# A change to a kernel

A Trainium2 kernel in Tile for eight cores. Each change is traced through the code before it is run; then its result is given, and at the end why.

## The inputs

From the reference program:

~~~python
kernel_name = 'mk_adaln_ffn_d2_seqx_r8_6ee376'
~~~

The reference program's inputs, by name, type and shape, before any split over the cores:

~~~text
x: bfloat16 [32, 128, 128]
fside_BxS_0: bfloat16 [32, 128]
cond_1024: bfloat16 [32, 128]
L0_cond_coeffs: bfloat16 [3, 3, 3]
L0_ffn_Wg: bfloat16 [128, 8]
L0_ffn_bg: bfloat16 [8]
L0_ffn_W1: bfloat16 [8, 128, 256]
L0_ffn_b1: bfloat16 [8, 256]
L0_ffn_W2: bfloat16 [8, 256, 128]
L0_ffn_b2: bfloat16 [8, 128]
L1_cond_Wx: bfloat16 [128, 128]
L1_cond_Wh: bfloat16 [128, 128]
L1_cond_b: bfloat16 [128]
L1_ffn_ln_scale: bfloat16 [128]
L1_ffn_ln_bias: bfloat16 [128]
L1_ffn_gate_w: bfloat16 [8, 128]
L1_ffn_Wg: bfloat16 [8, 128, 256]
L1_ffn_Wu: bfloat16 [8, 128, 256]
L1_ffn_Wd: bfloat16 [8, 256, 128]
L1_ffn_sWg: bfloat16 [128, 256]
L1_ffn_sWu: bfloat16 [128, 256]
L1_ffn_sWd: bfloat16 [256, 128]
~~~

## The kernel

This version passes the check below.

~~~python
import numpy as np
import ml_dtypes
from concourse import mybir
F32 = mybir.dt.float32
BF = mybir.dt.bfloat16
FP16 = mybir.dt.float16
AF = mybir.ActivationFunctionType
OP = mybir.AluOpType
AX = mybir.AxisListType
E = 8
D = 128
NB = 32
W = 2 * NB
SWEEPS = 5
TOL = 2.0 ** -9
POOL_E = (4, 5)
def input_shard_spec():
    b = ("core_a", "core_b", "hbm")
    return {
        "x": (b, None, None),
        "fside_BxS_0": (b, None),
        "cond_1024": (b, None),
    }
def _bc(ap, n):
    return ap.unsqueeze(len(ap.shape)).to_broadcast(list(ap.shape) + [n])
def _top2_gates(nc, pool, pre, lg, inv_t, eps, gt, w):
    v = nc.vector
    t3 = lambda n: pool.tile([128, 2, E], F32, name=pre + n)
    t2 = lambda n: pool.tile([128, 2], F32, name=pre + n)
    z, s2, rd = t2("z"), t2("s2"), t2("rd")
    mx, d, th, sel, den, ex, es = (t3(n) for n in "mx d th sel den ex es".split())
    for r in range(2):
        v.max(out=mx[:, r, :], in_=lg[:, r, :])
    yield
    w.tensor_tensor(d[:], lg, _bc(mx[:, :, 0], E), OP.subtract)
    yield
    v.tensor_tensor(sel[:], lg, _bc(mx[:, :, 1], E), OP.is_ge)
    yield
    nc.scalar.activation(th[:], d[:], AF.Tanh, scale=0.5 * inv_t)
    yield
    w.tensor_scalar(den[:], th[:], -1.0, 1.0, OP.mult, OP.add)
    v.reciprocal(den[:], den[:])
    yield
    w.tensor_scalar(ex[:], th[:], 1.0, None, OP.add)
    w.tensor_tensor(ex[:], ex[:], den[:], OP.mult)
    yield
    w.tensor_tensor(es[:], ex[:], sel[:], OP.mult)
    yield
    v.tensor_reduce(z[:], ex[:], AX.X, OP.add)
    v.tensor_reduce(s2[:], es[:], AX.X, OP.add)
    yield
    v.scalar_tensor_tensor(rd[:], z[:], float(eps), s2[:], OP.mult, OP.add)
    v.reciprocal(rd[:], rd[:])
    yield
    w.tensor_tensor(gt, es[:], _bc(rd[:], E), OP.mult)
    yield
def kernel(tc, ins, outs):
    nc = tc.nc
    out = outs[0]
    v, s, pe, g = nc.vector, nc.scalar, nc.tensor, nc.gpsimd
    const_np = np.zeros((128, 152), ml_dtypes.bfloat16)
    const_np[:, :128] = np.eye(128)
    mask_np = np.zeros((128, 12), np.float32)
    for n in range(4):
        for a in range(3):
            for b in range(3):
                r = n * 9 + a * 3 + b
                mask_np[r, 0:4] = (a >= 1, a == 0, a == 2, a != 2)
                mask_np[r, 4:8] = (b >= 1, b == 0, b == 2, b != 2)
                mask_np[r, 8 + n] = 1
    const_np[:, 128:152] = mask_np.view(ml_dtypes.bfloat16)
    const_d = nc.inline_tensor(const_np, "constbf")
    with tc.sbuf_pool(name="const", bufs=1) as cp, tc.sbuf_pool(name="work", bufs=1) as wp, \
            tc.sbuf_pool(name="rot", bufs=3) as rp, tc.psum_pool(name="ps", bufs=1) as pp:
        def bank(i, shape=(128, 512), dt=F32, name="bk"):
            return pp.tile(list(shape), dt, name=name, tag=f"k{i}", bufs=1)
        s.preload_act_table(AF.Gelu)
        f, c = ins["fside_BxS_0"], ins["cond_1024"]
        FC = [cp.tile([36, 128], BF, name=f"FC{i}") for i in range(2)]
        nc.sync.dma_start(out=FC[1][:], in_=c[:, :].unsqueeze(1).to_broadcast([4, 9, 128]))
        CT = cp.tile([128, 152], BF, name="CT")
        nc.scalar.dma_start(out=CT[:], in_=const_d[:])
        nc.sync.dma_start(out=FC[0][:], in_=f[:, :].unsqueeze(1).to_broadcast([4, 9, 128]))
        I = CT[:, 0:128]
        mk = CT[0:36, 128:152].bitcast(F32)
        cf = cp.tile([36, 3], BF, name="cf")
        nc.gpsimd.dma_start(
            out=cf[:], in_=ins["L0_cond_coeffs"][:, :, :].rearrange("a b c -> (a b) c").unsqueeze(0).to_broadcast([4, 9, 3])
        )
        X = [cp.tile([128, 2, D], BF, name=f"X{h}") for h in range(2)]
        xv_ = [ins["x"][2 * h:2 * h + 2, :, :].flatten().rearrange("(p r d) -> p r d", p=128, r=2) for h in range(2)]
        Wx = cp.tile([128, 128], BF, name="Wx")
        Wh = cp.tile([128, 128], BF, name="Wh")
        nc.scalar.dma_start(out=X[0][:], in_=xv_[0])
        nc.scalar.dma_start(out=Wx[:], in_=ins["L1_cond_Wx"][:, :])
        dz = cp.tile([128, 512], BF, name="dz")
        v.memset(dz[:], 0.0)
        bpad = cp.tile([128, 128], BF, name="bpad")
        v.memset(bpad[:], 0.0)
        bgp = cp.tile([128, 2, E], BF, name="bgp")
        v.memset(bgp[:], 0.0)
        nc.gpsimd.dma_start(out=bpad[0:1, :], in_=ins["L1_cond_b"][:].unsqueeze(0))
        nc.gpsimd.dma_start(out=X[1][:], in_=xv_[1])
        W1 = cp.tile([128, E, 256], BF, name="W1")
        W2 = cp.tile([128, E, 2, D], BF, name="W2")
        w1v = ins["L0_ffn_W1"][:, :, :].rearrange("e d h -> d e h")
        w2v = ins["L0_ffn_W2"][:, :, :].rearrange("e (p c) d -> p e c d", c=2)
        b1r = cp.tile([8, 256], BF, name="b1r")
        b2r = cp.tile([8, D], BF, name="b2r")
        nc.sync.dma_start(out=Wh[:], in_=ins["L1_cond_Wh"][:, :])
        nc.sync.dma_start(out=W1[:, 0:4, :], in_=w1v[:, 0:4, :])
        nc.sync.dma_start(out=b1r[:], in_=ins["L0_ffn_b1"][:, :])
        nc.sync.dma_start(out=W2[:, 0:4], in_=w2v[:, 0:4])
        nc.sync.dma_start(out=W1[:, 4:8, :], in_=w1v[:, 4:8, :])
        nc.sync.dma_start(out=W2[:, 4:8], in_=w2v[:, 4:8])
        nc.sync.dma_start(out=b2r[:], in_=ins["L0_ffn_b2"][:, :])
        Wg0 = cp.tile([128, E], BF, name="Wg0")
        nc.gpsimd.dma_start(out=Wg0[:], in_=ins["L0_ffn_Wg"][:, :])
        nc.gpsimd.dma_start(out=bgp[0:1, :, :], in_=ins["L0_ffn_bg"][:].unsqueeze(0).to_broadcast([2, E]).unsqueeze(0))
        hc4 = cp.tile([4, 128], BF, name="hc4")
        nc.gpsimd.dma_start(out=hc4[:], in_=c[:, :])
        gwr = cp.tile([8, 128], BF, name="gwr")
        nc.gpsimd.dma_start(out=gwr[:], in_=ins["L1_ffn_gate_w"][:, :])
        lnr = cp.tile([2, 128], BF, name="lnr")
        nc.gpsimd.dma_start(out=lnr[0:1, :], in_=ins["L1_ffn_ln_scale"][:].unsqueeze(0))
        nc.gpsimd.dma_start(out=lnr[1:2, :], in_=ins["L1_ffn_ln_bias"][:].unsqueeze(0))
        Wg = cp.tile([128, 9, 256], BF, name="Wg")
        Wu = cp.tile([128, 9, 256], BF, name="Wu")
        Wd = cp.tile([128, 9, 2, D], BF, name="Wd")
        nc.gpsimd.dma_start(out=Wg[:, 8, :], in_=ins["L1_ffn_sWg"][:, :])
        nc.gpsimd.dma_start(out=Wu[:, 8, :], in_=ins["L1_ffn_sWu"][:, :])
        nc.gpsimd.dma_start(out=Wd[:, 8], in_=ins["L1_ffn_sWd"][:, :].rearrange("(p c) d -> p c d", c=2))
        nc.gpsimd.dma_start(out=Wg[:, 0:8, :], in_=ins["L1_ffn_Wg"][:, :, :].rearrange("e d h -> d e h"))
        nc.gpsimd.dma_start(out=Wu[:, 0:8, :], in_=ins["L1_ffn_Wu"][:, :, :].rearrange("e d h -> d e h"))
        nc.gpsimd.dma_start(out=Wd[:, 0:8], in_=ins["L1_ffn_Wd"][:, :, :].rearrange("e (p c) d -> p e c d", c=2))
        e0 = cp.tile([128, 128], BF, name="e0")
        v.memset(e0[:], 0.0)
        v.memset(e0[0:1, :], 1.0)
        ones16 = cp.tile([128, 256], BF, name="ones16")
        v.memset(ones16[:], 1.0)
        one1 = cp.tile([128, 1], F32, name="one1")
        v.memset(one1[:], 1.0)
        mh = cp.tile([128, 2], F32, name="mh")
        g.memset(mh[:], -0.5)
        m128 = cp.tile([128, 128], F32, name="m128")
        g.memset(m128[:], 1.0 / 128)
        F36 = cp.tile([36, 3, 128], BF, name="F36")
        G36 = cp.tile([36, 2, 256], BF, name="G36")
        b1T = cp.tile([128, 2, 8], F32, name="b1T")
        h0T = cp.tile([128, 4], FP16, name="h0T")
        class Half:
            pass
        a, b = Half(), Half()
        for h, z in enumerate((a, b)):
            z.h = h
            z.xT = cp.tile([128, 256], BF, name=f"xT{h}")
            z.dW = cp.tile([128, 256], BF, name=f"dW{h}")
            z.gt0 = cp.tile([128, 2, E], F32, name=f"gtA{h}")
            z.gt1 = cp.tile([128, 2, E], F32, name=f"gtB{h}")
            z.yT = cp.tile([128, 256], BF, name=f"yT{h}")
            z.xp = cp.tile([128, 256], FP16, name=f"xp{h}")
            z.H = cp.tile([128, 256], FP16, name=f"H{h}")
            z.ends = [cp.tile([128, 2, NB + 1], FP16, name=f"end{h}{i}") for i in range(2)]
            z.mine = cp.tile([128, 2, D], BF, name=f"mine{h}")
            z.oes = {}
        y1 = [wp.tile([36, 128], BF, name=f"y1{i}") for i in range(2)]
        y2 = [wp.tile([36, 128], BF, name=f"y2{i}") for i in range(2)]
        def warm(n, k=0):
            wz = bank(k, name="wz")
            for _ in range(n):
                pe.matmul(wz[:], dz[:, 0:128], dz[:], start=True, stop=True)
        def powers():
            s.activation(y1[0][:], FC[0][:], AF.Identity, scale=mk[:, 0:1], bias=mk[:, 1:2])
            s.activation(y2[0][:], FC[0][:], AF.Identity, scale=mk[:, 2:3], bias=mk[:, 3:4])
            v.tensor_scalar(y1[1][:], FC[1][:], mk[:, 4:5], mk[:, 5:6], OP.mult, OP.add)
            v.tensor_scalar(y2[1][:], FC[1][:], mk[:, 6:7], mk[:, 7:8], OP.mult, OP.add)
            gtab(0)
            gtab(1)
            for i in (2, 1, 0):
                v.scalar_tensor_tensor(F36[:, i, :], y1[0][:], cf[:, i:i + 1], y2[0][:], OP.mult, OP.mult)
        def gtab(n):
            gv = G36[:, n // 2].rearrange("p (c n q) -> p n c q", c=2, n=2)[:, n % 2]
            v.scalar_tensor_tensor(gv, y1[1][:].rearrange("p (q c) -> p c q", c=2), mk[:, 8 + n:9 + n],
                                   y2[1][:].rearrange("p (q c) -> p c q", c=2), OP.mult, OP.mult)
        def transp(z):
            wps = bank(1 + z.h, (128, 256), BF, name="wps")
            for r in range(2):
                pe.transpose(wps[:, r * 128:(r + 1) * 128], X[z.h][:, r, :], I)
            s.copy(z.xT[:], wps[:])
        def cond(z):
            h = z.h
            P01 = bank(6, (128, 2, 256), name="P01")
            P2 = bank(5, (128, 256), name="P2")
            for i in (2, 1, 0):
                pe.matmul(P2[:] if i == 2 else P01[:, i, :], F36[:, i, :], G36[:, h, :], start=True, stop=True)
            yield
            ta = wp.tile([128, 256], F32, name=f"ta{h}")
            v.tensor_tensor(ta[:], z.xT[:], P2[:], OP.mult)
            yield
            v.tensor_tensor(ta[:], ta[:], P01[:, 1, :], OP.add)
            yield
            v.tensor_tensor(ta[:], ta[:], z.xT[:], OP.mult)
            yield
            v.tensor_tensor(z.dW[:], ta[:], P01[:, 0, :], OP.add)
            yield
        def router0(z):
            h = z.h
            lp = bank(7, (128, 2, E), name="lp")
            pe.matmul(lp[:].rearrange("p r e -> p (r e)"), e0[:], bgp[:].rearrange("p r e -> p (r e)"), start=True,
                      stop=False, skip_group_check=True)
            for r in range(2):
                pe.matmul(lp[:, r, :], z.dW[:, r * 128:(r + 1) * 128], Wg0[:], start=False, stop=r == 1,
                          skip_group_check=True)
            lg = wp.tile([128, 2, E], F32, name=f"lg{h}")
            v.tensor_copy(lg[:], lp[:])
            yield
            yield from _top2_gates(nc, wp, f"a{h}", lg[:], 1.0 / 5.0, 1e-9, z.gt0[:], v)
            z.gb = wp.tile([128, 2, E], BF, name=f"gb0{h}")
            v.tensor_copy(z.gb[:], z.gt0[:])
            yield
        def gates_t(z):
            gTp = bank(2, (8, 256), name="gTp")
            for r in range(2):
                pe.matmul(gTp[:, r * 128:(r + 1) * 128], z.gb[:, r, :], I, start=True, stop=True)
            z.gT = wp.tile([8, 256], BF, name=f"gT{z.h}")
            v.tensor_copy(z.gT[:], gTp[:])
        def up0(z, e):
            z.u[e] = bank(e % 2, (128, 2, 256), name="u")
            z.hh[e] = rp.tile([128, 2, 256], BF, name="h0", tag="h0")
            for cc in range(2):
                pe.matmul(z.u[e][:, cc, :], W1[:, e, cc::2], z.dW[:], start=True, stop=True)
        def gelu0(z, e, cc):
            s.activation(z.hh[e][:, cc, :], z.u[e][:, cc, :], AF.Gelu, bias=b1T[:, cc, e:e + 1])
        def down0(z, e):
            if e >= 6:
                z.oe[e] = bank((4, 2 if z.h == 0 else 0)[e - 6], (128, 2, D), name="oe")
                dst = z.oe[e]
            else:
                if e % 2 == 0:
                    z.oe[e] = bank((3, 4, 3)[e // 2], (128, 2, 2, D), name="oe")
                dst = z.oe[e - e % 2][:, e % 2]
            hh = z.hh.pop(e)
            for r in range(2):
                for cc in range(2):
                    pe.matmul(dst[:, r, :], hh[:, cc, r * 128:(r + 1) * 128], W2[:, e, cc, :],
                              start=cc == 0, stop=cc == 1)
        def prod0(z, e):
            n = 1 if e >= 6 else 2
            z.pr[e] = rp.tile([128, n, 2, D], BF, name="pr", tag="pr")
            gv_ = z.gt0[:, :, e:e + n].rearrange("p r e -> p e r")
            src = z.oe.pop(e)[:]
            v.tensor_tensor(z.pr[e][:], src.unsqueeze(1) if n == 1 else src, _bc(gv_, D), OP.mult)
        def accum0(z, e):
            if z.yp is None:
                z.yp = bank(7, (128, 256), name="yp")
            pr = z.pr.pop(e)
            for k in range(1 if e >= 6 else 2):
                for r in range(2):
                    pe.matmul(z.yp[:, r * 128:(r + 1) * 128], pr[:, k, r, :], I, start=e + k + r == 0, stop=False,
                              skip_group_check=True)
        def experts0(z):
            z.yp, z.u, z.hh, z.oe, z.pr = None, {}, {}, {}, {}
            up0(z, 0)
            yield
            prods = ({3: (0,), 4: (2,), 6: (4,), 7: (6,)}, {4: (0,), 5: (2,), 6: (4,), 7: (6,)})[z.h]
            for e in range(E):
                gelu0(z, e, 0)
                if e + 1 < E:
                    up0(z, e + 1)
                if e == 4:
                    gates_t(z)
                if e == 6:
                    accum0(z, 0)
                    pe.matmul(z.yp[:], b2r[:], z.gT[:], start=False, stop=False, skip_group_check=True)
                if e == 7:
                    accum0(z, 2)
                yield
                gelu0(z, e, 1)
                z.u.pop(e)
                if e:
                    down0(z, e - 1)
                for p in prods.get(e, ()):
                    prod0(z, p)
                if e == 6:
                    z.ps = sweep_bank(z, False, 5 if z.h == 0 else 2)
                if e == 7:
                    accum0(z, 4)
                yield
        def tail0(z):
            down0(z, E - 1)
            prod0(z, 7)
            yield
            accum0(z, 6)
            xp = bank(6 if z.h == 0 else 1, (128, 256), name="xp")
            pe.matmul(xp[:], Wx[:], z.xT[:], start=True, stop=False)
            pe.matmul(xp[:], bpad[:], ones16[:], start=False, stop=False)
            accum0(z, 7)
            yv, pv = classes(z.yT[:]), classes(z.yp[:])
            for ch in range(2):
                v.tensor_copy(yv[:, ch], pv[:, ch])
            yield
            for ch in range(2):
                pe.matmul(z.ps[:, 2 * ch:2 * ch + 2], Wx[:], yv[:, ch], start=False, stop=False, skip_group_check=True)
            yield
            pe.matmul(xp[:], Wx[:], z.yT[:], start=False, stop=True)
            v.tensor_scalar(z.xp[:], xp[:], 60000.0, -60000.0, OP.min, OP.max)
            yield
        def classes(ap):
            return ap.rearrange("p (c n q ch) -> p ch c n q", c=2, n=2, ch=2)
        def sweep_bank(z, stop, k):
            ps = bank(k, (128, 8, 2, NB), name="step")
            xv = classes(z.xT[:])
            for ch in range(2):
                pe.matmul(ps[:, 2 * ch:2 * ch + 2], Wx[:], xv[:, ch], start=ch == 0, stop=False, skip_group_check=True)
            pe.matmul(ps[:, 0:4], bpad[:], ones16[:], start=False, stop=stop, skip_group_check=True)
            return ps
        def cls(ap, k):
            return ap.rearrange("p (c n q ch) -> p c ch n q", c=2, n=2, ch=2)[:, k % 2, k // 2]
        def steps(z, ps, prev, last, end, mid=None):
            for k in range(4):
                if prev is not None:
                    pe.matmul(ps[:, k], Wh[:], prev, start=False, stop=True, skip_group_check=True)
                if last:
                    dst = cls(z.H[:], k)
                elif k == 3:
                    dst = end[:, :, 1:1 + NB]
                else:
                    st = rp.tile([128, 2, NB], FP16, name="st", tag=f"st{z.h}")
                    dst = st[:]
                s.activation(dst, ps[:, k], AF.Tanh)
                prev = dst
                if k == 2 and mid:
                    mid()
                yield
        def guess(z):
            yield from steps(z, sweep_bank(z, True, 2 + z.h), None, False, z.ends[1])
        def fill(z, k):
            ps = bank(k, (128, 8, 2, NB), name="step")
            xv = classes(z.xp[:])
            for ch in range(2):
                pe.matmul(ps[:, 2 * ch:2 * ch + 2], I, xv[:, ch], start=ch == 0, stop=False, skip_group_check=True)
            return ps
        def rnn(z):
            def mid():
                z.nps = fill(z, (6, 5)[w % 2])
            for w in range(SWEEPS):
                yield from steps(z, z.ps, z.ends[(w + 1) % 2][:, :, 0:NB], w == SWEEPS - 1, z.ends[w % 2],
                                 mid if w < SWEEPS - 1 else None)
                z.ps = z.nps
        def verify(zs):
            d = wp.tile([128, 2, 2, NB - 1], F32, name="vd")
            for z in zs:
                v.tensor_tensor(d[:, z.h], cls(z.H[:], 3)[:, :, 0:NB - 1], z.ends[SWEEPS % 2][:, :, 1:NB], OP.subtract)
                yield
            cn = wp.tile([128, 1], F32, name="vc")
            v.tensor_reduce(cn[:], d[:].rearrange("p h n q -> p (h n q)"), AX.X, OP.max, apply_absolute_value=True)
            v.tensor_scalar(cn[:], cn[:], TOL, None, OP.is_le)
            yield
            vp = bank(5, (1, 1), name="vp")
            pe.matmul(vp[:], cn[:], m128[:, 0:1], start=True, stop=True)
            bad = wp.tile([1, 1], mybir.dt.int32, name="bad")
            v.tensor_scalar(bad[:], vp[:], 1.0, None, OP.is_lt)
            a.flag = nc.values_load(bad[:], skip_runtime_bounds_check_because="only compared with 0")
            yield
        def redo(zs):
            B1 = lambda k, shape, name: bank(k, shape, name=name)
            with tc.If(a.flag != 0):
                for z in zs:
                    st = z.ends[SWEEPS % 2]
                    with tc.For_i(0, NB, 1):
                        ps = fill(z, 5)
                        prev = st[:, :, 0:NB]
                        for k in range(4):
                            pe.matmul(ps[:, k], Wh[:], prev, start=False, stop=True, skip_group_check=True)
                            prev = cls(z.H[:], k)
                            s.activation(prev, ps[:, k], AF.Tanh)
                        v.tensor_copy(st[:, :, 1:1 + NB], prev)
                z = zs[0]
                drain(router1(z, 5))
                sa = wp.tile([128, 2, D], F32, name="fa")
                yb = B1(6, [128, 2, D], "fy")
                for r in range(2):
                    pe.matmul(yb[:, r, :], z.yT[:, r * 128:(r + 1) * 128], I, start=True, stop=True)
                v.tensor_tensor(sa[:], yb[:], X[z.h][:], OP.add)
                fg = wp.tile([128, 2, 256], BF, name="fg")
                ft = wp.tile([128, 2, 256], BF, name="ft")
                for e in range(9):
                    gp, up = B1(5, [128, 2, 256], "fgp"), B1(6, [128, 2, 256], "fup")
                    for cc in range(2):
                        pe.matmul(gp[:, cc, :], Wg[:, e, cc::2], z.H[:], start=True, stop=True)
                        pe.matmul(up[:, cc, :], Wu[:, e, cc::2], z.H[:], start=True, stop=True)
                    s.activation(fg[:], gp[:], AF.Silu)
                    v.tensor_tensor(ft[:], fg[:], up[:], OP.mult)
                    po = B1(5, [128, 2, D], "fo")
                    for r in range(2):
                        for cc in range(2):
                            pe.matmul(po[:, r, :], ft[:, cc, r * 128:(r + 1) * 128], Wd[:, e, cc, :],
                                      start=cc == 0, stop=cc == 1)
                    for r in range(2):
                        if e == 8:
                            v.tensor_tensor(sa[:, r, :], sa[:, r, :], po[:, r, :], OP.add)
                        else:
                            v.scalar_tensor_tensor(sa[:, r, :], po[:, r, :], z.gt1[:, r, e:e + 1], sa[:, r, :],
                                                   OP.mult, OP.add)
                v.tensor_copy(z.mine[:], sa[:])
        def consts1():
            cps = bank(2, name="cps")
            gwp, lnp, mean_p, cb_p = cps[:, 0:8], cps[:, 8:10], cps[:, 16:24], cps[:, 24:32]
            pe.matmul(gwp, gwr[:], I[0:8, 0:8], start=True, stop=True)
            pe.matmul(lnp, lnr[:], I[0:2, 0:2], start=True, stop=True)
            gw = cp.tile([128, 8], F32, name="gw")
            v.tensor_copy(gw[:], gwp)
            ln = cp.tile([128, 2], F32, name="ln")
            v.tensor_copy(ln[:], lnp)
            gs = cp.tile([128, 8], F32, name="gs")
            v.tensor_scalar(gs[:], gw[:], ln[:, 0:1], None, OP.mult)
            lnb = cp.tile([128, 128], F32, name="lnb")
            v.tensor_copy(lnb[:], ln[:, 1:2].to_broadcast([128, 128]))
            yield
            pe.matmul(mean_p, m128[:], gs[:], start=True, stop=True)
            pe.matmul(cb_p, lnb[:], gw[:], start=True, stop=True)
            gc = cp.tile([128, 8], F32, name="gc")
            v.tensor_tensor(gc[:], gs[:], mean_p, OP.subtract)
            v.tensor_copy(Rt[:, 0:8], gc[:])
            v.tensor_tensor(Rt[:, 9:17], gc[:], Rt[:, 0:8], OP.subtract)
            v.memset(Rt[:, 8:9], 1.0)
            v.tensor_copy(cb[:], cb_p)
            yield
        Rt = cp.tile([128, 17], BF, name="Rt")
        cb = cp.tile([128, 8], F32, name="cb")
        def router1(z, k=7):
            h = z.h
            hsq = wp.tile([128, 256], F32, name=f"hsq{h}")
            v.tensor_tensor(hsq[:], z.H[:], z.H[:], OP.mult)
            yield
            rl = bank(k, (128, 2, 10), name="rl")
            for r in range(2):
                cs = slice(r * 128, (r + 1) * 128)
                pe.matmul(rl[:, r, 0:9], z.H[:, cs], Rt[:, 0:9], start=r == 0, stop=False, skip_group_check=True)
                pe.matmul(rl[:, r, 0:8], z.H[:, cs], Rt[:, 9:17], start=False, stop=False, skip_group_check=True)
                pe.matmul(rl[:, r, 9:10], hsq[:, cs], one1[:], start=False, stop=r == 1, skip_group_check=True)
            yield
            rs = wp.tile([128, 2, 10], F32, name=f"rs{h}")
            s.copy(rs[:], rl[:])
            mu2 = wp.tile([128, 2], F32, name=f"mu2{h}")
            g.tensor_tensor(mu2[:], rs[:, :, 8], rs[:, :, 8], OP.mult)
            g.tensor_scalar(mu2[:], mu2[:], -1.0 / 128, None, OP.mult)
            var = wp.tile([128, 2], F32, name=f"var{h}")
            g.tensor_tensor(var[:], rs[:, :, 9], mu2[:], OP.add)
            g.tensor_scalar(var[:], var[:], 1.0 / 128, 1e-5, OP.mult, OP.add)
            rstd = wp.tile([128, 2], F32, name=f"rstd{h}")
            g.tensor_tensor(rstd[:], var[:], mh[:], OP.pow)
            lg = wp.tile([128, 2, E], F32, name=f"lgb{h}")
            g.tensor_tensor(lg[:], rs[:, :, 0:8], _bc(rstd[:], E), OP.mult)
            g.tensor_tensor(lg[:], lg[:], cb[:].unsqueeze(1).to_broadcast([128, 2, E]), OP.add)
            yield
            yield from _top2_gates(nc, wp, f"b{h}", lg[:], 1.0, 1e-5, z.gt1[:], g)
        ORDERS = [[8] + list(range(8)), list(range(8)) + [8]]
        def g1(z, i):
            z.gp[i] = bank(0 if z.h == 0 else (0, 5)[i % 2], (128, 2, 256), name="gp")
            for cc in range(2):
                pe.matmul(z.gp[i][:, cc, :], Wg[:, ORDERS[z.h][i], cc::2], z.H[:], start=True, stop=True)
        def u1(z, i):
            z.up[i] = bank((1, 3)[i % 2], (128, 2, 256), name="up")
            for cc in range(2):
                pe.matmul(z.up[i][:, cc, :], Wu[:, ORDERS[z.h][i], cc::2], z.H[:], start=True, stop=True)
        def experts1(z, rt):
            nxt = lambda n: [next(rt, None) for _ in range(n)]
            oe, ts, wait, pend = None, {}, [], []
            z.gp, z.up, z.acc = {}, {}, None
            ORDER = ORDERS[z.h]
            n = len(ORDER)
            def acc():
                if z.acc is None:
                    z.acc = bank(7 if z.h == 0 else 6, (128, 2, D), name="acc")
                    for r in range(2):
                        pe.matmul(z.acc[:, r, :], z.yT[:, r * 128:(r + 1) * 128], I, start=r == 0, stop=False,
                                  skip_group_check=True)
                return z.acc
            def accum(last=False):
                p = pend.pop(0)
                accf = acc()[:].rearrange("p r d -> p (r d)")
                for k in range(2):
                    pe.matmul(accf, I, p[:, k].rearrange("p r d -> p (r d)"), start=False, stop=last and k == 1,
                              skip_group_check=True)
            def prods():
                while wait:
                    pe_, po = wait.pop(0)
                    p = rp.tile([128, 2, 2, D], BF, name="pr1", tag="pr")
                    gv_ = z.gt1[:, :, pe_ - 1:pe_ + 1].rearrange("p r e -> p e r")
                    v.tensor_tensor(p[:], po[:], _bc(gv_, D), OP.mult)
                    pend.append(p)
            def down(j):
                nonlocal oe
                e, t = ORDER[j], ts.pop(j)
                if e == 8:
                    for r in range(2):
                        for cc in range(2):
                            pe.matmul(acc()[:, r, :], t[:, cc, r * 128:(r + 1) * 128], Wd[:, e, cc, :],
                                      start=False, stop=j == n - 1 and r + cc == 2, skip_group_check=True)
                    return
                if e % 2 == 0:
                    oe = bank((4, 2)[e // 2 % 2], (128, 2, 2, D), name="oe1")
                for r in range(2):
                    for cc in range(2):
                        pe.matmul(oe[:, e % 2, r, :], t[:, cc, r * 128:(r + 1) * 128], Wd[:, e, cc, :],
                                  start=cc == 0, stop=cc == 1)
                if e % 2 == 1:
                    wait.append((e, oe))
            done = 0
            g1(z, 0)
            nxt(1)
            yield
            u1(z, 0)
            nxt(2)
            yield
            for i in range(n):
                e = ORDER[i]
                sg = rp.tile([128, 2, 256], BF, name="sg", tag="sg")
                ts[i] = rp.tile([128, 2, 256], BF, name="t1", tag="t1", bufs=4)
                s.activation(sg[:], z.gp.pop(i)[:], AF.Silu)
                if i + 1 < n:
                    u1(z, i + 1)
                nxt(1 if i < 5 else 0)
                yield
                if e in POOL_E:
                    us = rp.tile([128, 2, 256], BF, name="us", tag="us")
                    s.copy(us[:], z.up.pop(i)[:])
                    g.tensor_tensor(ts[i][:], sg[:], us[:], OP.mult)
                else:
                    v.tensor_tensor(ts[i][:], sg[:], z.up.pop(i)[:], OP.mult)
                if i + 1 < n:
                    g1(z, i + 1)
                if pend:
                    accum()
                lag = 2 if i and ORDER[i - 1] in POOL_E else 1
                while done <= i - lag:
                    down(done)
                    done += 1
                nxt((2, 2, 2, 2, 9)[i] if i < 5 else 0)
                if i >= 4:
                    prods()
                yield
            if ORDER[-1] == 8:
                prods()
                while pend:
                    accum()
                while done < n:
                    down(done)
                    done += 1
            else:
                while done < n:
                    down(done)
                    done += 1
                prods()
                yield
                while pend:
                    accum(len(pend) == 1)
            v.tensor_tensor(z.mine[:], z.acc[:], X[z.h][:], OP.add)
            yield
        def ship(z):
            h = z.h
            every = cp.tile([128, 8, 256], BF, name=f"every{h}")
            with tc.collective(replica_groups=[list(range(8))], shared_outs=[every[:]], sems=1) as cc_:
                (recv,) = cc_.sems
                cc_.remote_dma_broadcast_einops(every[:], z.mine[:].rearrange("p r d -> p (r d)"), remote_sem=recv,
                                                repeat="R p f -> S p R f")
                cc_.wait_inc(recv, 16, acquire=[every[:]])
            ov = out[:, :, :].rearrange("(R h n) t d -> h R (n t d)", R=8, h=2)[h].rearrange("R (p f) -> p R f", p=128)
            nc.sync.dma_start(out=ov, in_=every[:])
        def step(gen, n=1):
            ok = True
            for _ in range(n):
                ok = next(gen, 0) is None
            return ok
        def drain(*gens):
            gens = list(gens)
            while gens:
                gens = [q for q in gens if step(q)]
        ET = mybir.EngineType
        with tc.manual_schedule(engines={ET.PE, ET.Activation, ET.DVE}):
            warm(8)
            powers()
            transp(a)
            ca, cb_, ga, gb = cond(a), cond(b), guess(a), guess(b)
            step(ca)
            transp(b)
            step(ca)
            step(ga)
            gtab(2)
            step(gb)
            step(ca)
            step(ga)
            b1p = bank(4, (128, 2, 8), name="b1p")
            for cc in range(2):
                pe.matmul(b1p[:, cc, :], b1r[:, cc::2], I[0:8, 0:8], start=True, stop=True)
            warm(1)
            step(gb)
            step(ca)
            step(ga)
            step(gb)
            drain(ca)
            v.tensor_copy(b1T[:], b1p[:])
            step(ga)
            step(gb)
            l0a, l0b = experts0(a), experts0(b)
            rt = router0(a)
            step(l0a, 1)
            step(rt, 1)
            gtab(3)
            step(l0a, 1)
            step(rt, 3)
            h0p = bank(4, (128, 4), name="h0p")
            pe.matmul(h0p[:], hc4[:], I[0:4, 0:4], start=True, stop=True)
            v.tensor_scalar(h0T[:], h0p[:], 60000.0, -60000.0, OP.min, OP.max)
            for z in (a, b):
                for i in range(2):
                    g.tensor_copy(z.ends[i][:, :, 0:1], h0T[:, 2 * z.h:2 * z.h + 2].unsqueeze(2))
            step(l0a, 1)
            step(cb_)
            step(l0a, 1)
            drain(rt)
            while step(cb_):
                step(l0a)
            rtb = router0(b)
            cs = consts1()
            while 7 not in a.u:
                step(l0a)
            step(l0a)
            step(l0b, 1)
            drain(l0a)
            ta, tb = tail0(a), tail0(b)
            ra, rb = rnn(a), rnn(b)
            step(ta)
            step(l0b, 1)
            step(ta)
            step(l0b, 1)
            step(ta)
            step(ra)
            step(ta)
            n = 0
            while step(l0b):
                step(ra)
                if n in (0, 1, 2, 3):
                    step(rtb, 4)
                if n in (8, 9):
                    step(cs)
                n += 1
            drain(rtb)
            while step(tb):
                step(ra)
                warm(1, 3)
            while step(ra):
                warm(1, 3)
                step(rb)
            s.preload_act_table(AF.Silu)
            l1a = experts1(a, router1(a))
            while step(l1a):
                if not step(rb):
                    break
            drain(rb)
            drain(l1a)
            drain(verify((a, b)))
            redo((a, b))
            ship(a)
            l1b = experts1(b, router1(b, 6))
            drain(l1b)
            ship(b)
~~~

## The check

Each version is built for the chip and then run in the instruction-level simulator with its race detector on. The run must end, and the outputs must be finite and agree with the reference within bounds. A version can fail by a data race, a semaphore race, a deadlock, NaN or inf, wrong values, a read of memory that it has not written, or a refusal by the build. The simulator fills memory that was never written with NaN and refuses most reads of bytes that still belong to an earlier tile. Tile gives a tile its slot at its first write; tiles of one tag take their slots in the order in which the code first writes them, while other ready work may be reordered; a deadlock over slots is found when the kernel is built.

## Change 1, to the kernel above

~~~diff
--- before.py
+++ after.py
@@ -183,7 +183,7 @@
             v.scalar_tensor_tensor(gv, y1[1][:].rearrange("p (q c) -> p c q", c=2), mk[:, 8 + n:9 + n],
                                    y2[1][:].rearrange("p (q c) -> p c q", c=2), OP.mult, OP.mult)
         def transp(z):
-            wps = bank(1 + z.h, (128, 256), BF, name="wps")
+            wps = bank((1, 4)[z.h], (128, 256), BF, name="wps")
             for r in range(2):
                 pe.transpose(wps[:, r * 128:(r + 1) * 128], X[z.h][:, r, :], I)
             s.copy(z.xT[:], wps[:])
@@ -584,31 +584,34 @@
             transp(a)
             ca, cb_, ga, gb = cond(a), cond(b), guess(a), guess(b)
             step(ca)
+            step(ga)
             transp(b)
             step(ca)
+            warm(1)
+            gtab(2)
             step(ga)
-            gtab(2)
             step(gb)
             step(ca)
-            step(ga)
-            b1p = bank(4, (128, 2, 8), name="b1p")
+            b1p = bank(1, (128, 2, 8), name="b1p")
             for cc in range(2):
                 pe.matmul(b1p[:, cc, :], b1r[:, cc::2], I[0:8, 0:8], start=True, stop=True)
             warm(1)
+            step(ga)
             step(gb)
             step(ca)
-            step(ga)
-            step(gb)
+            warm(1)
             drain(ca)
             v.tensor_copy(b1T[:], b1p[:])
             step(ga)
             step(gb)
+            warm(1)
             l0a, l0b = experts0(a), experts0(b)
             rt = router0(a)
             step(l0a, 1)
             step(rt, 1)
+            step(l0a, 1)
+            step(gb)
             gtab(3)
-            step(l0a, 1)
             step(rt, 3)
             h0p = bank(4, (128, 4), name="h0p")
             pe.matmul(h0p[:], hc4[:], I[0:4, 0:4], start=True, stop=True)
@@ -634,8 +637,9 @@
             step(ta)
             step(l0b, 1)
             step(ta)
+            step(l0b, 2)
+            step(ta)
             step(l0b, 1)
-            step(ta)
             step(ra)
             step(ta)
             n = 0
~~~

### Trace

1. The hunks in order.
- `transp`: `wps` moves from banks 1 and 2 to banks `(1, 4)[z.h]`.
- Start: `step(ga)` moves ahead of `transp(b)`. `warm(1)` calls are added on k0, and `gtab(2)` comes before the second `step(ga)`. `b1p` moves from k4 to k1. The fourth `step(gb)` moves behind the second `step(l0a, 1)`, and `gtab(3)` behind that.
- Tail: `step(l0b, 2)` and `step(ta)` go ahead of the existing `step(l0b, 1)`, and one `step(ta)` is removed.

2. Does `wps` of b in k4 meet a live tile? `transp(b)` is the first user of k4, and `s.copy(z.xT[:], wps[:])` is its last reader. The next k4 tile is now `h0p`, written long after. The bf16 tile is 512 bytes per partition, inside one 2 KiB bank. The early `step(ga)` takes k2 through `sweep_bank(z, True, 2 + z.h)`; the old `wps` of b no longer sits there. It reads `xT` of a, which `transp(a)` has already copied. This closes.

3. `b1p` in k1: the previous holder is `wps` of a, read by its copy before. The next holder is `up0(z, 1)` in `bank(e % 2)`, issued in the second `step(l0a, 1)`. `v.tensor_copy(b1T[:], b1p[:])` stands before that, so the slot is released in time. `gelu0` reads `b1T` in that same step, also after the copy.

4. Are the four steps of each guess still there? For `ga`: before `transp(b)`, after `gtab(2)`, after `b1p`, after `b1T`, giving k = 0 to 3. For `gb`: after the second `ga`, after the third, after `b1T`, and after the second `step(l0a, 1)`, again four. `ends[1]` of b is therefore filled. k3 is next written by `down0(z, 0)` at e=1, after that last tanh. `gtab(3)` still precedes `step(cb_)`, which reads `G36[:, 1]`. The added `warm(1)` tiles on k0 come before `up0(z, 0)`, and each has no reader to wait for. All of these close.

5. The tail: the `l0b` calls, numbered. Call 1 is `up0(b, 0)`; the first half of expert e is call 2+2e and the second half 3+2e. One call stands before `drain(l0a)`. Formerly two more followed before the loop, total 3; now 1+2+1 follow, total 5. Loop pass n therefore makes call 6+n, formerly 4+n.

6. Does `rtb` finish in time? `router0` has 12 yields: one, ten in `_top2_gates`, one after `z.gb`. Passes n=0, 1, 2 give 12 steps. `gates_t(b)` runs in call 10 (e=4), which is pass n=4, so `z.gb` exists. Its `lp` in k7 follows the reads of a's `yp` in the second `step(ta)`. k3 for `down0(b, 0)` in call 5 follows `prod0(a, 4)`. These close too.

7. What happens to k2 around `step(cs)`, still fixed by `if n in (8, 9)`? `consts1` takes `cps = bank(2, ...)`. Its first step writes `gwp` and `lnp`; its second writes `mean_p` and `cb_p` in the same tile and reads them on DVE.
- Before: pass 8 is call 12 (e=5 first), pass 9 call 13 (e=5 second). `cps` is finished before call 15.
- After: pass 8 is call 14 (e=6 first), followed by the first `cs` step. Pass 9 makes call 15, the second half of e=6, which runs `z.ps = sweep_bank(z, False, 5 if z.h == 0 else 2)`; for b that is k2. Only then does the second `cs` step issue `pe.matmul(mean_p, m128[:], gs[:], ...)`.

8. The tag k2 has `bufs=1`. The first matmul of b's `sweep_bank` needs the slot that `cps` holds until its last accessor. Two of those accessors are the `mean_p` and `cb_p` matmuls, written later on PE. `tc.manual_schedule(engines={ET.PE, ...})` keeps PE in code order, so they cannot move ahead. Could the slot go early? A tile's release depends on all its accessors, and `v.tensor_copy(cb[:], cb_p)` is one more. PE waits for a release that only PE's own later instructions can bring: a cycle.

9. Weighing: the bank moves at the start all close. The extra two `l0b` calls shift the loop against the constants 8 and 9, so k2 is asked for while `cps` is half used. That is certain on every schedule with PE in order, and it should show as a slot deadlock when the kernel is built, ahead of any value.

Verdict before the run: it deadlocks (chance of passing: 4 in 100).

### Result

The version deadlocked.

~~~text
concourse.bass_interp.DeadlockException: Deadlock detected!
Tile step_629 (needed by I-630, InstMatmult from kernel.py::314) is waiting for a slot of tag 'k2' of pool 'ps' (bufs=1); all of that tag's slots are held by cps_611.
If the tiles on a line above must be live at the same time, raise bufs= for their tag or give some of them another tag.
Core 0, ins I-631, InstMatmult from kernel.py::314 deadlocked waiting for instruction I-630, InstMatmult from kernel.py::314 to start in instruction I-631
Core 0, ins I-632, InstMatmult from kernel.py::315 deadlocked waiting for instruction I-631, InstMatmult from kernel.py::314 to start in instruction I-632
Core 0, ins I-632, InstMatmult from kernel.py::315 deadlocked waiting for instruction I-630, InstMatmult from kernel.py::314 to start in instruction I-632
Core 0, ins I-633, InstMatmult from kernel.py::322 deadlocked waiting for instruction I-632, InstMatmult from kernel.py::315 to start in instruction I-633
Core 0, ins I-635, InstActivation from kernel.py::330 deadlocked waiting for instruction I-633, InstMatmult from kernel.py::322 to complete in instruction I-635
Core 0, ins I-637, InstMatmult from kernel.py::341 deadlocked waiting for instruction I-633, InstMatmult from kernel.py::322 to start in instruction I-637
Core 0, ins I-638, InstMatmult from kernel.py::341 deadlocked waiting for instruction I-637, InstMatmult from kernel.py::341 to start in instruction I-638
Core 0, ins I-639, InstMatmult from kernel.py::420 deadlocked waiting for instruction I-638, InstMatmult from kernel.py::341 to start in instruction I-639
Core 0, ins I-640, InstMatmult from kernel.py::421 deadlocked waiting for instruction I-639, InstMatmult from kernel.py::420 to start in instruction I-640
Core 0, ins I-642, InstTensorTensor from kernel.py::423 deadlocked waiting for instruction I-639, InstMatmult from concourse/kernels
~~~

## Trying a fix

Steps 7 and 8 found this. The message's `step_629`, needed by I-630, is the `sweep_bank` tile of b, and `cps_611`, which holds `k2`, is the half-used tile of `consts1`. The constants 8 and 9 have to drop by the two calls that the tail gained.

~~~diff
--- before.py
+++ after.py
@@ -648,5 +648,5 @@
                 if n in (0, 1, 2, 3):
                     step(rtb, 4)
-                if n in (8, 9):
+                if n in (6, 7):
                     step(cs)
                 n += 1
~~~

The `cs` steps again follow calls 12 and 13, so `cps` lies between `gTp` of call 10 and the sweep bank of call 15. The loop now has 12 full passes, so `ra` enters its last loop with 17 of 20 steps made. `rb` takes k6 in its third step, after `ra` step 20, while k6 was last used in step 16. A second, hidden fault remains possible but looks unlikely. Chance of passing: 93 in 100.

The patched version passed the check.

The run confirms that with `if n in (6, 7):` the version builds and agrees with the reference; the patched version was not run on a chip. The patch cures the fault: both `cs` steps again follow calls 12 and 13, where the passing kernel had them. No part of the change is given up. The constants did not have to drop by two, as the try says: with 7 and 8 the `cs` steps would follow calls 13 and 14, which also closes `cps` before call 15. The run does not test each hunk of the change alone.

## Why change 1 failed

The rule comes from Tile's slot release: a tile keeps its slot until all its accessors have run, and tiles of one tag are first written in code order. With `bufs=1`, and with the engines that use the tile kept in code order, a tile left open across a `yield`, with accessors still to come on the engine that makes the next tile's first write, must be finished before another generator first writes that tag. Before the change, only the call count protected `consts1`: both of its steps followed calls earlier than call 15.

On a chip. The build stops while the instructions are being ordered, so no program exists and nothing reaches a chip.

The trace in hindsight. The forecast was right. Step 7 decided it, by counting the `l0b` calls against passes 8 and 9; step 8 turned the overlap on k2 into the cycle. Both hold on a recount, as do the 12 yields of `router0` in step 6 and the four steps each for `ga` and `gb` in step 4.

Step 8 rested on `manual_schedule` keeping PE in code order, whose definition is not printed; the message's chain of PE matmuls, each waiting for an earlier one to start, agrees with it. The patched version keeps the bank moves and the added calls, so the closures in steps 2 to 6 held in the simulator. No second fault showed.

To carry over. When calls to one generator are added before a loop that fires another generator at fixed pass numbers, recount which call each pass now makes. Check that a single-slot PSUM tile left open across a `yield` is finished before another generator first writes that tag.
